# A change to a kernel

A Trainium2 kernel in raw Bass for eight cores. Each change is traced through the code before it is run; then its result is given, and at the end why.

## The inputs

From the reference program:

~~~python
kernel_name = 'mk_sandwich_d1_jaxref_1024_8283ee'
def setup_inputs(seed: int = 0):
    np.random.seed(seed)
    _w = jnp.asarray
    def _L0_attn_setup():
        import jax, jax.numpy as jnp
        import numpy as np
        D_MODEL = 1024
        N_HEADS = 16
        HEAD_DIM = 64
        WINDOW = 512
        ROPE_BASE = 10000.0
        def _rope_tables(L, hd, dtype):
            inv_freq = 1.0 / ROPE_BASE ** (jnp.arange(0, hd, 2, dtype=jnp.float32) / hd)
            freqs = jnp.arange(L, dtype=jnp.float32)[:, None] * inv_freq[None, :]
            cos = jnp.repeat(jnp.cos(freqs), 2, axis=-1).astype(dtype)
            sin = jnp.repeat(jnp.sin(freqs), 2, axis=-1).astype(dtype)
            return (cos, sin)
        def _rotate_half(x):
            x1 = x[..., ::2]
            x2 = x[..., 1::2]
            return jnp.stack((-x2, x1), axis=-1).reshape(x.shape)
        key = jax.random.key(seed)
        k1, k2, k3 = jax.random.split(key, 3)
        x = jax.random.normal(k1, (1, 4096, D_MODEL), jnp.float32)
        w_qkv = jax.random.normal(k2, (D_MODEL, 3 * D_MODEL), jnp.float32) * 0.02
        w_out = jax.random.normal(k3, (D_MODEL, D_MODEL), jnp.float32) * 0.02
        return {'x': x, 'w_qkv': w_qkv, 'w_out': w_out}
    _L0_attn_in = _L0_attn_setup()
    def _L0_ffn_setup():
        import jax, jax.numpy as jnp
        import numpy as np
        DIM = 1024
        def _reference_tuple_inner(x, W_r, W_k, W_v, mu_r, mu_k):
            B, T, C = x.shape
            x_prev = jnp.concatenate([jnp.zeros((B, 1, C), x.dtype), x[:, :-1, :]], axis=1)
            xr = mu_r * x + (1.0 - mu_r) * x_prev
            xk = mu_k * x + (1.0 - mu_k) * x_prev
            r = jax.nn.sigmoid(jnp.einsum('btc,dc->btd', xr, W_r))
            k = jnp.einsum('btc,dc->btd', xk, W_k)
            k_act = jnp.square(jax.nn.relu(k))
            out = r * jnp.einsum('btc,dc->btd', k_act, W_v)
            new_state = x[:, -1, :]
            return (out, new_state)
        key = jax.random.key(seed)
        ks = jax.random.split(key, 6)
        B, T, C = (8, 2048, DIM)
        x = jax.random.normal(ks[0], (B, T, C), dtype=jnp.float32)
        s = 1.0 / np.sqrt(C)
        W_r = jax.random.uniform(ks[1], (C, C), jnp.float32, -s, s)
        W_k = jax.random.uniform(ks[2], (C, C), jnp.float32, -s, s)
        W_v = jax.random.uniform(ks[3], (C, C), jnp.float32, -s, s)
        mu_r = jax.random.uniform(ks[4], (C,), jnp.float32)
        mu_k = jax.random.uniform(ks[5], (C,), jnp.float32)
        return {'x': x, 'W_r': W_r, 'W_k': W_k, 'W_v': W_v, 'mu_r': mu_r, 'mu_k': mu_k}
    _L0_ffn_in = _L0_ffn_setup()
    _d = {
        "L0_attn_x": _L0_attn_in["x"],
        "L0_attn_w_qkv": _L0_attn_in["w_qkv"],
        "L0_attn_w_out": _L0_attn_in["w_out"],
        "L0_ffn_W_r": _L0_ffn_in["W_r"],
        "L0_ffn_W_k": _L0_ffn_in["W_k"],
        "L0_ffn_W_v": _L0_ffn_in["W_v"],
        "L0_ffn_mu_r": _L0_ffn_in["mu_r"],
        "L0_ffn_mu_k": _L0_ffn_in["mu_k"],
    }
    _x0 = _d["L0_attn_x"]
    _d["L0_attn_x"] = jax.random.normal(jax.random.fold_in(jax.random.key(seed), 1), (4, 4096, 1024), dtype=_x0.dtype)
    del _x0
    return _d
~~~

## The kernel

This version passes the check below. Parts that the changes do not touch are left out, as marked.

~~~python
import numpy as np
import ml_dtypes
import concourse.bass as bass
import concourse.mybir as mybir
from concourse.bass_utils import run_bass_kernel_spmd
from contextlib import ExitStack
F32 = mybir.dt.float32
BF16 = mybir.dt.bfloat16
AF = mybir.ActivationFunctionType
ALU = mybir.AluOpType
AX = mybir.AxisListType
bfloat16 = ml_dtypes.bfloat16
D = 1024
NH = 16
HD = 64
EXT = 2560
NT = 20
QT0 = 3
NQ = NT - QT0
OUT_T = 2048
MASKV = -1e30
EPS = 1e-5
R = 6
XR = 5
RV = 6
PR = 4
TS = 16
SEMS = (
    "setup", "masks", "mask0", "mask1", "consts_on", "pzero", "wk", "wv", "wq", "wo", "wfk", "wfr", "wfv",
    "x0", "x1", "x2r", "x3", "x4", "tab0", "tab1", "tab2", "tab3", "spA", "spB",
    "mv1", "rstd1", "xln", "mm", "free0", "free1", "free2", "free3", "free6", "free7", "nat",
    "sc", "mx", "ex", "pt0", "pt1", "pt2", "pt3", "av", "oev",
    "mv2", "rstd2", "nb2", "t1n", "x2",
    "ld0", "ld1", "ld2", "res0", "res1", "res2", "res3", "res4", "res5", "mv3", "rstd3", "xl2", "mix", "relu", "sig", "mv4", "rstd4", "nb4", "t2", "ob", "store0", "store1", "store2", "store3", "store4", "store5",
)
MM_SLOT = {"x": -2, "k0": 1, "k1": 2, "q0": 3, "kt": 6, "q1": 6, "v0": 8, "qt": 9, "v1": 10, "ot": 40,
           "w0": 44, "w1": 47}
STEP_SLOT = {"xload": -23, "tabload": -20, "stats1": -9, "rstd1": -7, "norm1": -6, "stats2a": 45,
             "stats2b": 48, "rstd2": 48, "nb2": 50, "apply2": 51, "add2": 53, "spill": 53}
HEAD_SLOT = {
    0: {"xload": -30, "tabload": -30, "stats1": -14, "rstd1": -12, "norm1": -12, "x": -10,
        "k0": 34, "k1": 35, "kt": 38, "v0": 54, "v1": 61},
    1: {"xload": -29, "tabload": -25, "stats1": -13, "rstd1": -10, "norm1": -10, "x": -8,
        "k0": 37, "k1": 38, "kt": 39, "v0": 62, "v1": 63},
    2: {"xload": -28, "tabload": -24, "stats1": -8, "rstd1": -8, "norm1": -8, "x": -4,
        "k0": 39, "k1": 40, "kt": 42, "v0": 64, "v1": 66},
    3: {"xload": -27, "tabload": -20, "stats1": -7, "rstd1": -5, "norm1": -4, "x": 1,
        "k0": 42, "k1": 46, "kt": 49, "q0": 48, "q1": 49, "qt": 50, "v0": 67, "v1": 68},
}
S_OFF = 12
EX_LAG = 2
PT_LAG = 0
AV_LAG = 8
OEV_LAG = 9
F_OFF = 328
UNITS = ([("fk", i) for i in range(8)] +
         [("fr", 0), ("fr", 1), ("fr", 2), ("fr", 3), ("fv", 0), ("fv", 1), ("fr", 4), ("fr", 5),
          ("fv", 2), ("fv", 3), ("fr", 6), ("fr", 7), ("fv", 4), ("fv", 5), ("fv", 6), ("fv", 7)])
EARLY_SLOT = {"stats3": 54, "rstd3": 56, "norm3": 57, "tx": 59}
MASK_OFF = -8
PREP = 21
ITEM_STEP = 1
ITEM_SLOT = {"ld": -8, "stats3": -2, "rstd3": -1, "norm3": 0, "tx": 3}
MIX0 = 313
MIX0_STEP = 1
MIX_LEAD = 11
OUT_LAG = {"ff": 2, "rstd4": 2, "nb4": 3, "t2": 3, "ob": 6, "store": 14, "res": -5}
WF_SLOT = {"wfk": 303, "wfr": 323, "wfv": 318}
FULL_SLOT = 332
N_FIRST = -30
def slot_table():
    table = {}
    for t in range(NT):
        steps = {} if t < QT0 else {w: TS * t + off for w, off in {**MM_SLOT, **STEP_SLOT}.items()}
        steps.update(HEAD_SLOT.get(t, {}))
        for what, n in steps.items():
            table[(what, n)] = t
    for t in range(4, 8):
        table[("mask", TS * t + MASK_OFF)] = t
    for i in range(5):
        for what, off in EARLY_SLOT.items():
            table[(what, TS * (QT0 + i) + off)] = i
    for i in range(5, 17):
        sup, o = divmod(i - 1, 4)
        for what, off in ITEM_SLOT.items():
            table[(what, F_OFF + 24 * sup - PREP + ITEM_STEP * o + off)] = i
    for c in range(8):
        table[("mix", MIX0 + MIX0_STEP * c)] = c
        for sup in range(1, 4):
            table[("mix", F_OFF + 24 * sup - MIX_LEAD + c)] = 8 * sup + c
    for sup in range(4):
        for i, (kind, j) in enumerate(UNITS):
            n = F_OFF + 24 * sup + i
            table[(kind, n)] = 8 * sup + j
            if kind == "fv":
                table[("ff", n + OUT_LAG["ff"])] = 8 * sup + j
                if j % 2 == 1:
                    for what in ("rstd4", "nb4", "t2", "ob", "store", "res"):
                        table[(what, n + OUT_LAG[what])] = 4 * sup + j // 2
    for what, n in WF_SLOT.items():
        table[(what, n)] = 0
    return table
AT = slot_table()
N_LAST = max(max(n for what, n in AT), TS * (NT - 1) + S_OFF + 15 + max(AV_LAG, OEV_LAG)) + 1
def tile_at(n, what):
    return AT.get((what, n))
def mm_units():
    table, uses, count = {}, {}, 0
    for n in range(N_FIRST, N_LAST):
        for kind in list(MM_SLOT) + ["tx", "fk", "fr", "fv"]:
            t = tile_at(n, kind)
            if t is not None:
                if n < FULL_SLOT:
                    bank = 6 + count % 2
                else:
                    bank = (6, 7, 0, 1, 2, 3)[count % 6]
                table[(kind, t)] = (len(table), bank, uses.get(bank, 0))
                uses[bank] = uses.get(bank, 0) + 1
                count += 1
    return table
MMI = mm_units()
def mm_no(kind, t):
    return MMI[(kind, t)][0] + 1
def pair_no(t, p):
    return (t - QT0) * 8 + p
def head_at(n, lag):
    t, h = divmod(n - lag - S_OFF, TS)
    return (t, h) if QT0 <= t < NT else None
def head_no(t, h):
    return (t - QT0) * 16 + h
def group_no(t, g):
    return (t - QT0) * 4 + g
def rope_no(t, i):
    if t < QT0:
        return 2 * t + i
    return 6 + 4 * (t - QT0) + i
def build_nc():
    nc = bass.Bass("TRN2", target_bir_lowering=False)
    d_x = nc.dram_tensor("x_ext", [EXT, D], F32, kind="ExternalInput").ap()
    d_wqkv = nc.dram_tensor("wqkv", [D, 3 * D], F32, kind="ExternalInput").ap()
    d_wout = nc.dram_tensor("wout", [D, D], F32, kind="ExternalInput").ap()
    d_wr = nc.dram_tensor("wr", [D, D], F32, kind="ExternalInput").ap()
    d_wk = nc.dram_tensor("wk", [D, D], F32, kind="ExternalInput").ap()
    d_wv = nc.dram_tensor("wv", [D, D], F32, kind="ExternalInput").ap()
    d_tabs = nc.dram_tensor("tabs", [128, EXT], F32, kind="ExternalInput").ap()
    d_mus = nc.dram_tensor("mus", [128, 16], F32, kind="ExternalInput").ap()
    d_consts = nc.dram_tensor("consts", [128, 8], F32, kind="ExternalInput").ap()
    d_ident = nc.dram_tensor("ident", [128, 128], BF16, kind="ExternalInput").ap()
    d_mq = nc.dram_tensor("mq", [128, 5 * 640], BF16, kind="ExternalInput").ap()
    d_out = nc.dram_tensor("out", [OUT_T, D], F32, kind="ExternalOutput").ap()
    d_spill = nc.dram_tensor("x2spill", [NQ * 128, D], F32, kind="Internal").ap()
    es = ExitStack()
    S = {n: es.enter_context(nc.semaphore(n)) for n in SEMS}
    nums = sorted(h.num for h in S.values())
    rng = range(nums[0], nums[-1] + 1)
    assert len(nums) == len(rng)
    nc.all_engine_barrier()
    nc.gpsimd.dma_reset(rng)
    nc.gpsimd.sem_clear(rng)
    nc.all_engine_barrier()
    with es:
        consts = es.enter_context(nc.sbuf_tensor("sb_consts", [128, 8], F32))
        mus = es.enter_context(nc.sbuf_tensor("sb_mus", [128, 16], F32))
        ident = es.enter_context(nc.sbuf_tensor("sb_ident", [128, 128], BF16))
        wbig = es.enter_context(nc.sbuf_tensor("wbig", [128, 24 * 1024], BF16))
        CE = consts[:, 2:3]
        CH = consts[:, 3:4]
        def wslice(base, c, lo, n):
            return wbig[:, base * 8192 + c * 1024 + lo:base * 8192 + c * 1024 + lo + n]
        with ExitStack() as p1:
            def sb(name, shape, dt):
                return p1.enter_context(nc.sbuf_tensor(name, shape, dt))
# ... lines 173 to 180 left out
            kqnat = sb("kqnat", [128, 2048], BF16)
            x2T = sb("x2T", [128, 2 * 8 * 520], BF16)
            xr0 = sb("xr0", [128, 4096], BF16)
            xl2a = sb("xl2a", [128, 1024], BF16)
            sneg = sb("sneg", [128, 2 * 1280], F32)
            Pn = sb("Pn", [128, PR * 1280], BF16)
            PT = sb("PT", [128, PR * 1280], BF16)
            onat = sb("onat", [128, 1024], BF16)
            oTs = sb("oTs", [128, 1024], BF16)
            t1 = sb("t1", [128, 1024], F32)
            mqs = sb("mqs", [128, 3 * 640], BF16)
            nm = sb("nm", [128, 32], F32)
            rs = sb("rs", [128, 32], F32)
            rl = sb("rl", [128, 8], F32)
            st1 = sb("st1", [128, 32], F32)
            st2 = sb("st2", [128, 32], F32)
            st3 = sb("st3", [128, 32], F32)
            st4 = sb("st4", [128, 32], F32)
            PS = p1.enter_context(nc.psum_tensor("PS", [128, 4096], F32))
            PSf = PS.ap()
            PSb = PS.ap().bitcast(BF16)
            t1h = t1.ap().bitcast(BF16)
            xln = xll[:, 0:2048]
            xlt = xll[:, 2048:4096]
            tmpA = tmpAB[:, 0:1024]
            tmpB = tmpAB[:, 1024:2048]
            knat = kqnat[:, 0:1024]
            qnat = kqnat[:, 1024:2048]
            dch = xl2a
            qE = qEO[:, 0:2048]
            qO = qEO[:, 2048:4096]
            kaT = xll
            xk_half = (xb.ap().bitcast(BF16)[:, 0:4096], Pn[:, 0:4096])
            xr_half = (xr0[:, 0:4096], PT[:, 0:4096])
            ffb = sneg[:, 0:2048]
            kTf = kT.ap().bitcast(F32)
            rb = qEO.ap().bitcast(F32)
            vf = v_nat.ap().bitcast(F32)
            def mm_col(kind, t):
                return MMI[(kind, t)][1] * 512
            def empty_sem(kind, t):
                return S["free%d" % MMI[(kind, t)][1]]
            def empty_cnt(kind, t):
                return MMI[(kind, t)][2] + 1
            def wait_bank(pe, kind, t):
                bank, uses = MMI[(kind, t)][1:]
                if uses > 0:
                    pe.wait_ge(S["free%d" % bank], uses)
                elif bank < 4:
                    pe.wait_ge(S["mx"], NQ * 16)
            def xsem(t):
                return S[("x0", "x1", "x2r", "x3", "x4")[t % XR]]
            def ptsem(pr):
                return S["pt%d" % (pr % PR)]
            def tabsem(t):
                return S["tab%d" % (t % 4)]
            def spsem(t):
                return S["spA"] if t % 2 == 0 else S["spB"]
            def odd_even_cnt(t, first):
                return 16 * ((t - first) // 2 + 1)
            def x_tile(t):
                return xb[:, (t % XR) * 1024:(t % XR) * 1024 + 1024]
            def xlt_part(t, lo, n):
                if t < 2:
                    return t1h[:, t * 1024 + lo:t * 1024 + lo + n]
                if t < 4:
                    return (onat if t == 2 else oTs)[:, lo:lo + n]
                return xlt[:, (t % 2) * 1024 + lo:(t % 2) * 1024 + lo + n]
            def stat(tab, t, k, n):
                return tab[:, (t % 2) * 16 + k:(t % 2) * 16 + k + n]
            def s_pieces(t, base):
                pieces = []
                for kb in range(5):
                    if t == QT0 and kb == 0:
                        continue
                    col = base + kb * 128
                    slot = (t - 4 + kb) % R
                    if pieces:
                        kb0, col0, n0 = pieces[-1]
                        if col0 // 512 == col // 512 and (t - 4 + kb0) % R + n0 == slot:
                            pieces[-1] = (kb0, col0, n0 + 1)
                            continue
                    pieces.append((kb, col, 1))
                return pieces
            def x2_tile(i):
                if i < 5:
                    return x_tile(i + QT0)
                j = (i - 5) % 3
                return xb[:, 2048:3072] if j == 2 else tmpAB[:, j * 1024:(j + 1) * 1024]
            def xl2_part(i, lo, n):
                if i < 5:
                    return xl2a[:, lo:lo + n]
                return kqnat[:, (i % 2) * 1024 + lo:(i % 2) * 1024 + lo + n]
            def res_tile(g):
                return (kTf if g % 6 < 3 else vf)[:, (g % 3) * 1024:(g % 3) * 1024 + 1024]
            def stat2(tab, i, k, n):
                return tab[:, (i % 2) * 16 + k:(i % 2) * 16 + k + n]
            def spilled(eng, i):
                eng.wait_ge(spsem(i + QT0), odd_even_cnt(i + QT0, QT0))
            def sync_program(sync):
                for dst, src in ((consts, d_consts), (ident, d_ident), (mus, d_mus)):
                    sync.dma_start(out=dst[:], in_=src).then_inc(S["setup"], 16)
                for n in range(N_FIRST, N_LAST):
                    at = head_at(n, PT_LAG)
                    if at is not None and at[1] % 2 == 1:
                        pr = pair_no(at[0], at[1] // 2)
                        sync.wait_ge(S["ex"], 2 * pr + 2)
                        if pr >= PR:
                            sync.wait_ge(S["av"], pr - PR + 1)
                        b = (pr % PR) * 1280
                        sync.dma_start_transpose(out=bass.AP(PT, b, [[PR * 1280, 128], [128, 10], [1, 128]]),
                                                 in_=Pn[:, b:b + 1280]).then_inc(ptsem(pr), 16)
                    t = tile_at(n, "xload")
                    if t is not None:
                        if t >= XR:
                            if t - XR < QT0:
                                sync.wait_ge(S["xln"], t - XR + 1)
                            else:
                                sync.wait_ge(spsem(t - XR), odd_even_cnt(t - XR, QT0))
                            if 0 <= t - XR - QT0 < 5:
                                sync.wait_ge(S["xl2"], t - XR - QT0 + 1)
                        sync.dma_start(out=x_tile(t), in_=d_x[t * 128:(t + 1) * 128, :]).then_inc(xsem(t), 16)
                    if n == 44:
                        sync.wait_ge(S["wk"], 64)
                        sync.dma_start(out=mqs[:, 0:640], in_=d_mq[:, 2560:3200]).then_inc(S["masks"], 16)
                    t = tile_at(n, "mask")
                    if t is not None:
                        if t >= 6:
                            sync.wait_ge(S["mx"], head_no(t - 2, 15) + 1)
                        sync.dma_start(out=mqs[:, 640 * (1 + t % 2):640 * (2 + t % 2)],
                                       in_=d_mq[:, (t - 4) * 640:(t - 3) * 640]).then_inc(S["mask%d" % (t % 2)], 16)
                    t = tile_at(n, "tabload")
                    if t is not None:
                        if t >= 4:
                            done = "k1" if t - 4 < QT0 else "q1"
                            sync.wait_ge(empty_sem(done, t - 4), empty_cnt(done, t - 4))
                        sync.dma_start(out=tabs[:, (t % 4) * 128:(t % 4) * 128 + 128],
                                       in_=d_tabs[:, t * 128:(t + 1) * 128]).then_inc(tabsem(t), 16)
                    t = tile_at(n, "spill")
                    if t is not None:
                        sync.wait_ge(S["x2"], t - QT0 + 1)
                        sync.dma_start(out=d_spill[(t - 3) * 128:(t - 2) * 128, :], in_=x_tile(t)).then_inc(spsem(t), 16)
                    i = tile_at(n, "ld")
                    if i is not None:
                        spilled(sync, i)
                        if i < 7:
                            sync.wait_ge(S["nat"], rope_no(NT - 1, 3) + 1)
                        elif i == 7:
                            spilled(sync, 17 - QT0)
                        else:
                            sync.wait_ge(S["xl2"], i - 2)
                        sync.dma_start(out=x2_tile(i), in_=d_spill[i * 128:(i + 1) * 128, :]).then_inc(
                            S["ld%d" % ((i - 5) % 3)], 16)
                    g = tile_at(n, "res")
                    if g is not None:
                        spilled(sync, g + 1)
                        if g < 3:
                            sync.wait_ge(S["mx"], NQ * 16)
                        elif g < 6:
                            sync.wait_ge(S["av"], NQ * 8)
                        else:
                            sync.wait_ge(S["store%d" % (g % 6)], 16 * (g // 6))
                        sync.dma_start(out=res_tile(g), in_=d_spill[(g + 1) * 128:(g + 2) * 128, :]).then_inc(
                            S["res%d" % (g % 6)], 16)
                    g = tile_at(n, "store")
                    if g is not None:
                        sync.wait_ge(S["ob"], g + 1)
                        sync.dma_start(out=d_out[g * 128:(g + 1) * 128, :], in_=res_tile(g)).then_inc(
                            S["store%d" % (g % 6)], 16)
                for g in range(10, 16):
                    sync.wait_ge(S["store%d" % (g % 6)], 16 * (g // 6 + 1))
            def transposes(pe, kind, t, src, base):
                col = 2 * mm_col(kind, t)
                for c in range(8):
                    last = pe.transpose(PSb[:, col + c * 128:col + (c + 1) * 128],
                                        src[:, base + c * 128:base + (c + 1) * 128], ident[:])
                last.then_inc(S["mm"], 1)
            def product(pe, kind, t, base, lo):
                col = mm_col(kind, t)
                for c in range(8):
                    last = pe.matmul(PSf[:, col:col + 512], xlt_part(t, c * 128, 128),
                                     wslice(base, c, lo, 512), start=(c == 0), stop=(c == 7))
                last.then_inc(S["mm"], 1)
            def scores(pe, t, h):
                no = head_no(t, h)
                if h == 0:
                    pe.wait_ge(empty_sem("kt", t), empty_cnt("kt", t))
                    pe.wait_ge(empty_sem("qt", t), empty_cnt("qt", t))
                if no >= 2:
                    pe.wait_ge(S["mx"], no - 1)
                p, odd = divmod(h, 2)
                qq = qO if odd else qE
                qc = (t % 2) * 1024 + p * 128
                for kb, col, nb in s_pieces(t, odd * 1024):
                    kc = (p * R + (t - 4 + kb) % R) * 128
                    last = pe.matmul(PSf[:, col:col + nb * 128], qq[:, qc:qc + 128],
                                     kT[:, kc:kc + nb * 128], start=True, stop=True)
                last.then_inc(S["sc"], 1)
            def weighted(pe, t, p):
                pr = pair_no(t, p)
                g = p // 2
                first_kb = 1 if t == QT0 else 0
                pe.wait_ge(ptsem(pr), 16 * (pr // PR + 1))
                if p == 0:
                    pe.wait_ge(empty_sem("v1", t), empty_cnt("v1", t))
                if p % 2 == 0 and group_no(t, g) >= 2:
                    pe.wait_ge(S["oev"], group_no(t, g) - 1)
                for odd in range(2):
                    h = 2 * p + odd
                    col = 2048 + (g % 2) * 512 + (h % 4) * 64
                    for kb in range(first_kb, 5):
                        pc = (pr % PR) * 1280 + (odd * 5 + kb) * 128
                        vc = ((t - 4 + kb) % RV) * 1024 + h * 64
                        last = pe.matmul(PSf[:, col:col + 64], PT[:, pc:pc + 128], v_nat[:, vc:vc + 64],
                                         start=(kb == first_kb), stop=(kb == 4))
                last.then_inc(S["av"], 1)
            def tensor_program(pe):
                pe.wait_ge(S["setup"], 48)
                for n in range(N_FIRST, N_LAST):
                    t = tile_at(n, "x")
                    if t is not None:
                        wait_bank(pe, "x", t)
                        pe.wait_ge(S["xln"], t + 1)
                        transposes(pe, "x", t, xln, (t % 2) * 1024)
                    t = tile_at(n, "k0")
                    if t is not None:
                        if t == 0:
                            pe.wait_ge(S["wk"], 64)
                        wait_bank(pe, "k0", t)
                        pe.wait_ge(empty_sem("x", t), empty_cnt("x", t))
                        product(pe, "k0", t, 1, 0)
                    t = tile_at(n, "k1")
                    if t is not None:
                        wait_bank(pe, "k1", t)
                        product(pe, "k1", t, 1, 512)
                    t = tile_at(n, "q0")
                    if t is not None:
                        if t == QT0:
                            pe.wait_ge(S["wq"], 64)
                        wait_bank(pe, "q0", t)
                        product(pe, "q0", t, 0, 0)
                    t = tile_at(n, "kt")
                    if t is not None:
                        wait_bank(pe, "kt", t)
                        pe.wait_ge(S["nat"], rope_no(t, 1) + 1)
                        transposes(pe, "kt", t, knat, 0)
                    t = tile_at(n, "q1")
                    if t is not None:
                        wait_bank(pe, "q1", t)
                        product(pe, "q1", t, 0, 512)
                    t = tile_at(n, "v0")
                    if t is not None:
                        if t == 0:
                            pe.wait_ge(S["wv"], 64)
# ... lines 435 to 437 left out
                    if t is not None:
                        if t == QT0:
                            pe.wait_ge(S["consts_on"], 1)
                        wait_bank(pe, "qt", t)
                        pe.wait_ge(S["nat"], rope_no(t, 3) + 1)
                        transposes(pe, "qt", t, qnat, 0)
                    t = tile_at(n, "v1")
# ... lines 445 to 448 left out
                    if t is not None:
                        wait_bank(pe, "ot", t)
                        pe.wait_ge(S["oev"], group_no(t, 3) + 1)
                        transposes(pe, "ot", t, onat, 0)
                    for h, kind in enumerate(("w0", "w1")):
# ... lines 454 to 468 left out
                    at = head_at(n, AV_LAG)
                    if at is not None and at[1] % 2 == 1:
                        weighted(pe, at[0], at[1] // 2)
                    i = tile_at(n, "tx")
                    if i is not None:
                        wait_bank(pe, "tx", i)
                        pe.wait_ge(S["xl2"], i + 1)
                        col = 2 * mm_col("tx", i)
                        for c in range(8):
                            last = pe.transpose(PSb[:, col + c * 128:col + (c + 1) * 128], xl2_part(i, c * 128, 128),
                                                ident[:])
                        last.then_inc(S["mm"], 1)
                    u = tile_at(n, "fk")
                    if u is not None:
                        sup, j = divmod(u, 8)
                        if u == 0:
                            pe.wait_ge(S["wfk"], 64)
                        if j == 0:
                            pe.wait_ge(S["mix"], sup + 1)
                        wait_bank(pe, "fk", u)
                        col = mm_col("fk", u)
                        for c in range(8):
                            last = pe.matmul(PSf[:, col:col + 512], wslice(1, c, j * 128, 128),
                                             xk_half[sup % 2][:, c * 512:c * 512 + 512], start=(c == 0), stop=(c == 7))
                        last.then_inc(S["mm"], 1)
                    u = tile_at(n, "fr")
                    if u is not None:
                        sup, j = divmod(u, 8)
                        o, h = divmod(j, 2)
                        if u == 0:
                            pe.wait_ge(S["wfr"], 64)
                        wait_bank(pe, "fr", u)
                        col = mm_col("fr", u)
                        for c in range(8):
                            last = pe.matmul(PSf[:, col:col + 512],
                                             xr_half[sup % 2][:, c * 512 + o * 128:c * 512 + o * 128 + 128],
                                             wslice(0, c, h * 512, 512), start=(c == 0), stop=(c == 7))
                        last.then_inc(S["mm"], 1)
                    u = tile_at(n, "fv")
                    if u is not None:
                        sup, j = divmod(u, 8)
# ... lines 510 to 512 left out
                        if j == 0:
                            pe.wait_ge(empty_sem("fk", sup * 8 + 7), empty_cnt("fk", sup * 8 + 7))
                        wait_bank(pe, "fv", u)
                        col = mm_col("fv", u)
                        for c in range(8):
                            last = pe.matmul(PSf[:, col:col + 512], kaT[:, c * 512 + o * 128:c * 512 + o * 128 + 128],
                                             wslice(2, c, h * 512, 512), start=(c == 0), stop=(c == 7))
                        last.then_inc(S["mm"], 1)
            def rope(ve, kind, t, i):
                no = rope_no(t, i)
                base = mm_col(kind, t)
                toff = (no % 2) * 512
                tb = (t % 4) * 128
                if no >= 2:
                    ve.wait_ge(S["nat"], no - 1)
                ve.wait_ge(S["mm"], mm_no(kind, t))
                ve.tensor_tensor(bass.AP(tmpAB, toff, [[2048, 128], [64, 8], [32, 2], [1, 32]]),
# ... lines 530 to 535 left out
            def row_max(ve, t, h):
                no = head_no(t, h)
                lo = 128 if t == QT0 else 0
                mcol = (1 + t % 2 if 4 <= t <= 7 else 0) * 640
                ve.wait_ge(S["sc"], no + 1)
                if no == 0:
                    ve.wait_ge(S["masks"], 16)
                if 4 <= t <= 7 and h == 0:
                    ve.wait_ge(S["mask%d" % (t % 2)], 16 * (t // 2 - 1))
                if no >= 4:
                    ve.wait_ge(S["ex"], no - 3)
                col = (h % 2) * 1024
                dst = (no % 4) * 640
                ve.tensor_tensor_reduce(out=sneg[:, dst + lo:dst + 640], in0=PSf[:, col + lo:col + 640],
                                        in1=mqs[:, mcol + lo:mcol + 640], scale=-0.125, scalar=3e38,
                                        op0=ALU.add, op1=ALU.min,
                                        accum_out=nm[:, (t % 2) * 16 + h:(t % 2) * 16 + h + 1]).then_inc(S["mx"], 1)
            def stats3(ve, i):
                if i < 5:
                    ve.wait_ge(S["x2"], i + 1)
                else:
                    ve.wait_ge(S["ld%d" % ((i - 5) % 3)], 16 * ((i - 5) // 3 + 1))
                ve.bn_stats(stat2(st3, i, 0, 6), x2_tile(i)[:, 0:512])
                ve.bn_stats(stat2(st3, i, 6, 6), x2_tile(i)[:, 512:1024])
                ve.drain()
                ve.bn_aggr(stat2(st3, i, 12, 2), stat2(st3, i, 0, 12)).then_inc(S["mv3"], 1)
            def norm3(ve, i):
                ve.wait_ge(S["rstd3"], i + 1)
                if 1 <= i < 5:
                    ve.wait_ge(S["mm"], mm_no("tx", i - 1))
                elif i >= 7:
                    ve.wait_ge(S["mm"], mm_no("tx", i - 2))
                elif i >= 5:
                    ve.wait_ge(S["mm"], mm_no("qt", NT - 1))
                ve.tensor_scalar(xl2_part(i, 0, 1024), x2_tile(i), stat2(st3, i, 12, 1),
                                 stat2(st3, i, 14, 1), ALU.subtract, ALU.mult).then_inc(S["xl2"], 1)
            def mix_chunk(ve, u):
                sup, c = divmod(u, 8)
                cur = (sup % 2) * 4160
                if c == 0:
                    ve.wait_ge(empty_sem("tx", 4 + 4 * sup), empty_cnt("tx", 4 + 4 * sup))
                    if sup == 0:
                        spilled(ve, 15 - QT0)
# ... lines 579 to 588 left out
                    if sup >= 2:
                        ve.wait_ge(S["mm"], mm_no("fr", (sup - 2) * 8 + 7))
                d = dch[:, (c % 2) * 512:(c % 2) * 512 + 512]
                x = bass.AP(x2T, cur + c * 520 + 8, [[8320, 128], [1, 512]])
# ... lines 593 to 601 left out
            def ff_out(ve, u):
                g, h = divmod(u, 2)
                col = mm_col("fv", u)
                ve.wait_ge(S["mm"], mm_no("fv", u))
                ve.wait_ge(S["sig"], u + 1)
                if u == 0:
                    ve.wait_ge(S["ex"], NQ * 16)
                if h == 0 and g >= 2:
                    ve.wait_ge(S["ob"], g - 1)
                fo = (g % 2) * 1024 + h * 512
                ve.tensor_tensor(ffb[:, fo:fo + 512], PSf[:, col:col + 512],
                                 rb[:, (u % 4) * 512:(u % 4) * 512 + 512], ALU.mult).then_inc(empty_sem("fv", u), 1)
                ve.drain()
                ve.bn_stats(stat2(st4, g, 6 * h, 6), ffb[:, fo:fo + 512])
# ... lines 616 to 618 left out
            def vector_program(ve):
                for n in range(N_FIRST, N_LAST):
# ... lines 621 to 626 left out
                    at = head_at(n, OEV_LAG)
                    if at is not None and at[1] % 4 == 3:
                        t, h = at
                        g = h // 4
# ... lines 631 to 647 left out
                    if t is not None:
# ... lines 649 to 651 left out
                        ve.drain()
                        ve.bn_aggr(stat(st1, t, 12, 2), stat(st1, t, 0, 12)).then_inc(S["mv1"], 1)
                    t = tile_at(n, "norm1")
                    if t is not None:
                        ve.wait_ge(S["rstd1"], t + 1)
                        if t >= 2:
                            ve.wait_ge(S["mm"], mm_no("x", t - 2))
                        ve.tensor_scalar(xln[:, (t % 2) * 1024:(t % 2) * 1024 + 1024], x_tile(t), stat(st1, t, 12, 1),
                                         stat(st1, t, 14, 1), ALU.subtract, ALU.mult).then_inc(S["xln"], 1)
                    t = tile_at(n, "stats2a")
                    if t is not None:
# ... lines 663 to 692 left out
            def rstd_of(sc, tab, t, done):
                sc.activation(stat(tab, t, 14, 1), stat(tab, t, 13, 1), AF.Ln, bias=CE, scale=1.0)
                sc.drain()
                sc.activation(stat(tab, t, 14, 1), stat(tab, t, 14, 1), AF.Exp, bias=0.0, scale=CH).then_inc(S[done], 1)
            def exps(sc, t, h):
                no = head_no(t, h)
                pr = no // 2
                lo = 128 if t == QT0 else 0
                sc.wait_ge(S["mx"], no + 1)
                if no == 0:
                    sc.wait_ge(S["pzero"], 1)
                if h % 2 == 0 and pr >= PR:
                    sc.wait_ge(ptsem(pr), 16 * (pr // PR))
                if h == 0 and t >= QT0 + 2:
                    sc.wait_ge(S["oev"], group_no(t - 2, 3) + 1)
                src = (no % 4) * 640
                dst = (pr % PR) * 1280 + (h % 2) * 640
                hc = (t % 2) * 16 + h
                sc.activation(Pn[:, dst + lo:dst + 640], sneg[:, src + lo:src + 640], AF.Exp,
                              bias=nm[:, hc:hc + 1], scale=-1.0, accum_out=rs[:, hc:hc + 1]).then_inc(S["ex"], 1)
            def x2T_out(sc, i):
                col = 2 * mm_col("tx", i)
                sc.wait_ge(S["mm"], mm_no("tx", i))
                src = PSb[:, col:col + 1024].rearrange("p (c f) -> p c f", c=8)
                if i == 0:
                    dst = bass.AP(x2T, 7, [[8320, 128], [520, 8], [1, 1]])
                    src = src[:, :, 127:128]
                else:
                    sup, o = divmod(i - 1, 4)
                    if sup >= 2 and o == 0:
                        sc.wait_ge(S["mix"], sup - 1)
                    dst = bass.AP(x2T, (sup % 2) * 4160 + 8 + o * 128, [[8320, 128], [520, 8], [1, 128]])
                sc.activation(dst, src, AF.Copy).then_inc(empty_sem("tx", i), 1)
            def kact_out(sc, u):
                sup, j = divmod(u, 8)
                col = mm_col("fk", u)
                sc.wait_ge(S["mm"], mm_no("fk", u))
                sc.activation(PSf[:, col:col + 512], PSf[:, col:col + 512], AF.Relu).then_inc(S["relu"], 1)
                sc.wait_ge(S["relu"], u + 1)
                if sup > 0 and j == 0:
                    sc.wait_ge(S["mm"], mm_no("fv", sup * 8 - 1))
                sc.activation(kaT[:, j * 512:(j + 1) * 512], PSf[:, col:col + 512],
                              AF.Square).then_inc(empty_sem("fk", u), 1)
            def sig_out(sc, u):
                col = mm_col("fr", u)
                r = rb[:, (u % 4) * 512:(u % 4) * 512 + 512]
                sc.wait_ge(S["mm"], mm_no("fr", u))
                if u == 0:
                    sc.wait_ge(S["mx"], NQ * 16)
                if u >= 4:
                    sc.wait_ge(empty_sem("fv", u - 4), empty_cnt("fv", u - 4))
                sc.activation(r, PSf[:, col:col + 512], AF.Exp, bias=0.0, scale=-1.0).then_inc(empty_sem("fr", u), 1)
                sc.drain()
                sc.activation(r, r, AF.Ln, bias=1.0, scale=1.0)
                sc.drain()
                sc.activation(r, r, AF.Exp, bias=0.0, scale=-1.0).then_inc(S["sig"], 1)
            def scalar_program(sc):
                sc.wait_ge(S["setup"], 48)
                for n in range(N_FIRST, N_LAST):
# ... lines 752 to 767 left out
                    for h, kind in enumerate(("v0", "v1")):
                        t = tile_at(n, kind)
                        if t is not None:
                            col = mm_col(kind, t)
                            vc = (t % RV) * 1024 + h * 512
                            sc.wait_ge(S["mm"], mm_no(kind, t))
                            if h == 0 and t - RV >= QT0 - 4 and t >= RV and t - RV + 4 >= QT0:
                                sc.wait_ge(S["av"], pair_no(min(t - RV + 4, NT - 1), 7) + 1)
                            sc.activation(v_nat[:, vc:vc + 512], PSf[:, col:col + 512],
# ... lines 777 to 790 left out
                    for h, kind in enumerate(("w0", "w1")):
                        t = tile_at(n, kind)
                        if t is not None:
                            col = mm_col(kind, t)
                            sc.wait_ge(S["mm"], mm_no(kind, t))
                            if t > QT0 and h == 0:
                                sc.wait_ge(S["x2"], t - QT0)
                            sc.activation(t1[:, h * 512:h * 512 + 512], PSf[:, col:col + 512],
                                          AF.Copy).then_inc(empty_sem(kind, t), 1)
                    u = tile_at(n, "fk")
                    if u is not None:
                        kact_out(sc, u)
                    u = tile_at(n, "fr")
                    if u is not None:
                        sig_out(sc, u)
                    i = tile_at(n, "tx")
                    if i is not None:
                        x2T_out(sc, i)
                    t = tile_at(n, "rstd1")
                    if t is not None:
                        sc.wait_ge(S["mv1"], t + 1)
                        rstd_of(sc, st1, t, "rstd1")
                    t = tile_at(n, "rstd2")
                    if t is not None:
# ... lines 815 to 835 left out
            def weight_load(gp, dst, src, sem):
                for c in range(4):
                    gp.dma_start(out=dst[:, 2 * c:2 * c + 2, :], in_=src[:, 2 * c:2 * c + 2, :]).then_inc(S[sem], 16)
            def gpsimd_program(gp):
                big = wbig.ap().rearrange("p (m c f) -> p m c f", m=3, c=8)
                qkv = d_wqkv.rearrange("(c p) (m f) -> p m c f", p=128, m=3)
                gp.wait_ge(S["x1"], 16)
                weight_load(gp, big[:, 1], qkv[:, 1], "wk")
                weight_load(gp, big[:, 0], qkv[:, 0], "wq")
                weight_load(gp, big[:, 2], qkv[:, 2], "wv")
# ... lines 846 to 848 left out
                for n in range(N_FIRST, N_LAST):
                    for i, kind in ((0, "k0"), (1, "k1"), (2, "q0"), (3, "q1")):
                        t = tile_at(n, kind)
                        if t is not None:
                            no = rope_no(t, i)
                            toff = (no % 2) * 512
                            dst = knat if i < 2 else qnat
                            gp.wait_ge(empty_sem(kind, t), empty_cnt(kind, t))
                            if i == 0 and t > 0:
                                gp.wait_ge(S["mm"], mm_no("kt", t - 1))
                            if i == 2 and t > QT0:
                                gp.wait_ge(S["mm"], mm_no("qt", t - 1))
                            gp.tensor_tensor(dst[:, (i % 2) * 512:(i % 2) * 512 + 512], tmpA[:, toff:toff + 512],
                                             tmpB[:, toff:toff + 512], ALU.add).then_inc(S["nat"], 1)
                    t = tile_at(n, "add2")
                    if t is not None:
# ... lines 865 to 893 left out
def _prep_shared(inputs):
# ... lines 895 to 900 left out
    wq = w_qkv[:, 0:D][:, perm]
    wk = w_qkv[:, D:2 * D][:, perm]
    wv = w_qkv[:, 2 * D:3 * D]
    wqkv_p = np.ascontiguousarray(np.concatenate([wq, wk, wv], axis=1))
    wout = np.ascontiguousarray(inputs["L0_attn_w_out"], dtype=np.float32)
    wr = np.ascontiguousarray(inputs["L0_ffn_W_r"].T, dtype=np.float32)
# ... lines 907 to 911 left out
    ident = np.eye(128, dtype=bfloat16)
    return dict(wqkv=wqkv_p, wout=wout, wr=wr, wk=wkf, wv=wvf, mus=mus, ident=ident)
def _consts_for(half):
    consts = np.zeros((128, 8), np.float32)
    consts[:, 2] = EPS
    consts[:, 3] = -0.5
    return consts
def _tabs_for(pos):
    p = np.maximum(pos, 0).astype(np.float64)
    inv_freq = 1.0 / 10000.0 ** (np.arange(0, HD, 2, dtype=np.float64) / HD)
    fr = p[:, None] * inv_freq[None, :]
    cos = np.cos(fr)
    sin = np.sin(fr)
    t = np.zeros((EXT, 128), np.float32)
    t[:, 0:32] = cos
    t[:, 32:64] = cos
    t[:, 64:96] = -sin
    t[:, 96:128] = sin
    return t
def _tabs_sbufmajor(t):
    out = np.zeros((128, EXT), np.float32)
    for j in range(NT):
        out[:, j * 128:(j + 1) * 128] = t[j * 128:(j + 1) * 128, :]
    return out
def _mq_for(half):
    ii = np.arange(128)
    first = np.where(ii[None, :] >= ii[:, None] + 1, 0.0, MASKV).astype(np.float32)
    diag = np.where(ii[None, :] <= ii[:, None], 0.0, MASKV).astype(np.float32)
    out = np.zeros((128, 5, 640), np.float32)
    out[:, :, 0:128] = first[:, None, :]
    out[:, :, 512:640] = diag[:, None, :]
    if half == 0:
        for q in range(4):
            out[:, q, 0:(4 - q) * 128] = MASKV
    return out.reshape(128, 5 * 640).astype(bfloat16)
def kernel(L0_attn_x, L0_attn_w_qkv, L0_attn_w_out, L0_ffn_W_r, L0_ffn_W_k,
# ... lines 948 to 959 left out
    for core in range(8):
# ... lines 961 to 965 left out
        in_maps.append({
            "x_ext": x_ext,
            "wqkv": sh["wqkv"], "wout": sh["wout"],
            "wr": sh["wr"], "wk": sh["wk"], "wv": sh["wv"],
            "tabs": (tabs_o if half else tabs_e),
            "mus": sh["mus"], "consts": _consts_for(half),
# ... lines 972 to 977 left out
    for core in range(8):
# ... lines 979 to 982 left out
~~~

## The check

Each version is built for the chip and then run in the instruction-level simulator with its race detector on. The run must end, and the outputs must be finite and agree with the reference within bounds. A version can fail by a data race, a semaphore race, a deadlock, NaN or inf, wrong values, a read of memory that it has not written, or a refusal by the build. The simulator fills memory that was never written with NaN and refuses most reads of bytes that still belong to an earlier tile. The race detector takes semaphore waits and drains, with what follows from them, as order. Queue order serves between TensorE's matmuls and transposes, except in the row-tile case below; on another engine it does not order a compute instruction's write after an earlier compute instruction's read, whatever the distance. It also counts as data races, when nothing orders them, two engines on one PSUM bank and 32-partition quadrant, reads included; two matmuls from different row tiles of one tiling mode into one bank and quadrant; and two Pool instructions in which different Q7 cores both read or both write the same 16 partitions, the cores being counted from each operand's start partition. A wait on an engine's compute instruction covers its earlier compute instructions. Most reads of SBUF or PSUM bytes last written under another tensor's name are refused, padding included.

## Change 1, to the kernel above

~~~diff
--- before.py
+++ after.py
@@ -28,7 +28,7 @@
 SEMS = (
     "setup", "masks", "mask0", "mask1", "consts_on", "pzero", "wk", "wv", "wq", "wo", "wfk", "wfr", "wfv",
     "x0", "x1", "x2r", "x3", "x4", "tab0", "tab1", "tab2", "tab3", "spA", "spB",
-    "mv1", "rstd1", "xln", "mm", "free0", "free1", "free2", "free3", "free6", "free7", "nat",
+    "mv1", "rstd1", "xln", "mm", "free0", "free1", "free2", "free3", "free4", "free5", "free6", "free7", "nat",
     "sc", "mx", "ex", "pt0", "pt1", "pt2", "pt3", "av", "oev",
     "mv2", "rstd2", "nb2", "t1n", "x2",
     "ld0", "ld1", "ld2", "res0", "res1", "res2", "res3", "res4", "res5", "mv3", "rstd3", "xl2", "mix", "relu", "sig", "mv4", "rstd4", "nb4", "t2", "ob", "store0", "store1", "store2", "store3", "store4", "store5",
@@ -67,6 +67,7 @@
 OUT_LAG = {"ff": 2, "rstd4": 2, "nb4": 3, "t2": 3, "ob": 6, "store": 14, "res": -5}
 WF_SLOT = {"wfk": 303, "wfr": 323, "wfv": 318}
 FULL_SLOT = 332
+HEAD_END = 60
 N_FIRST = -30
 def slot_table():
     table = {}
@@ -104,13 +105,18 @@
 N_LAST = max(max(n for what, n in AT), TS * (NT - 1) + S_OFF + 15 + max(AV_LAG, OEV_LAG)) + 1
 def tile_at(n, what):
     return AT.get((what, n))
+HEAD_USES = {}
 def mm_units():
     table, uses, count = {}, {}, 0
+    HEAD_USES.clear()
     for n in range(N_FIRST, N_LAST):
         for kind in list(MM_SLOT) + ["tx", "fk", "fr", "fv"]:
             t = tile_at(n, kind)
             if t is not None:
-                if n < FULL_SLOT:
+                if n < HEAD_END:
+                    bank = (6, 7, 0, 1, 2, 3, 4, 5)[count % 8]
+                    HEAD_USES[bank] = uses.get(bank, 0) + 1
+                elif n < FULL_SLOT:
                     bank = 6 + count % 2
                 else:
                     bank = (6, 7, 0, 1, 2, 3)[count % 6]
@@ -226,8 +232,11 @@
                 bank, uses = MMI[(kind, t)][1:]
                 if uses > 0:
                     pe.wait_ge(S["free%d" % bank], uses)
-                elif bank < 4:
+                if bank < 4 and kind in ("tx", "fk", "fr", "fv") and uses == HEAD_USES.get(bank, 0):
                     pe.wait_ge(S["mx"], NQ * 16)
+            def wait_head(pe, bank):
+                if HEAD_USES.get(bank, 0) > 0:
+                    pe.wait_ge(S["free%d" % bank], HEAD_USES[bank])
             def xsem(t):
                 return S[("x0", "x1", "x2r", "x3", "x4")[t % XR]]
             def ptsem(pr):
@@ -299,6 +308,8 @@
                                 sync.wait_ge(spsem(t - XR), odd_even_cnt(t - XR, QT0))
                             if 0 <= t - XR - QT0 < 5:
                                 sync.wait_ge(S["xl2"], t - XR - QT0 + 1)
+                        if t == 4:
+                            sync.wait_ge(S["wk"], 64)
                         sync.dma_start(out=x_tile(t), in_=d_x[t * 128:(t + 1) * 128, :]).then_inc(xsem(t), 16)
                     if n == 44:
                         sync.wait_ge(S["wk"], 64)
@@ -369,6 +380,9 @@
                 if no >= 2:
                     pe.wait_ge(S["mx"], no - 1)
                 p, odd = divmod(h, 2)
+                if no < 2:
+                    wait_head(pe, 2 * odd)
+                    wait_head(pe, 2 * odd + 1)
                 qq = qO if odd else qE
                 qc = (t % 2) * 1024 + p * 128
                 for kb, col, nb in s_pieces(t, odd * 1024):
@@ -383,6 +397,8 @@
                 pe.wait_ge(ptsem(pr), 16 * (pr // PR + 1))
                 if p == 0:
                     pe.wait_ge(empty_sem("v1", t), empty_cnt("v1", t))
+                if p % 2 == 0 and group_no(t, g) < 2:
+                    wait_head(pe, 4 + g)
                 if p % 2 == 0 and group_no(t, g) >= 2:
                     pe.wait_ge(S["oev"], group_no(t, g) - 1)
                 for odd in range(2):
~~~

### Trace

**Step 1. The hunks in order.**
- `SEMS` gains `free4` and `free5`.
- `HEAD_END = 60` is added.
- `mm_units` sends units with n < 60 round banks (6,7,0,1,2,3,4,5) and records `HEAD_USES`.
- `wait_bank` waits on `mx` under a new condition, and `wait_head` is new.
- The sync `xload` of t=4 waits for `wk` >= 64.
- `scores` waits for head banks when no < 2.
- `weighted` waits for bank 4+g in groups 0 and 1.

**Step 2. Semaphores.** Can the two names break the setup? `len(nums) == len(rng)` needs contiguous numbers, and both names come from the same comprehension. The list stays under 100 names against the 256 on the core, of which some are reserved. `dma_reset` and `sem_clear` take the whole `rng`, so both start at zero.

**Step 3. Bank table by hand.** Slots under 60 come from `HEAD_SLOT` for t=0..3. The first unit of t=4 is x at 64-2=62. The count, unit and bank are:
- 0 x0→6, 1 x1→7, 2 x2→0, 3 x3→1
- 4 k0(0)→2, 5 k1(0)→3, 6 k0(1)→4, 7 k1(1)→5
- 8 kt0→6, 9 k0(2)→7, 10 kt1→0, 11 k1(2)→1
- 12 k0(3)→2, 13 kt2→3, 14 k1(3)→4, 15 q0(3)→5
- 16 kt3→6, 17 q1(3)→7, 18 qt3→0, 19 v0(0)→1

So `HEAD_USES` is 3 for banks 6, 7, 0 and 1, and 2 for banks 2, 3, 4 and 5. Then v1(0) at 61 is count 20, bank 6; x4 at 62 goes to bank 7; v0(1) at 62 goes to bank 6. The order of kinds within one n (for example k1(1) before kt0 at 38) is the order in `tensor_program`, so `mm_no` is unchanged.

**Step 4. Bank reuse inside the head.** Does each second writer wait for the reader? kt0 in bank 6 has uses=1 and waits for free6 >= 1, x0's evacuation. v0(0) in bank 1 waits for free1 >= 2, k1(2)'s. qt3 waits for free0 >= 2. The branch `if uses > 0` runs for every kind. The printed evacuations increment `empty_sem(kind, ...)`, which follows the table. The evacuations of x, kt and qt and the end of `rope` are in left-out lines. The printed waits for them also use `empty_sem`, so the count they must supply is clear, though their text is not visible.

**Step 5. Can different increments meet one `free` wait?** free1 is incremented for x3, k1(2) and v0(0), perhaps by two engines. The matmul of k1(2) waits for free1 >= 1, and that of v0(0) for free1 >= 2, so the increments form a chain. A wait for k1(2) (`tabload` of t=6, free1 >= 2) can only be met after both earlier increments. k0(3) waits for x3 as free1 >= 1. `tabload` of t=4 waits for free3 >= 1, k1(0); t=5 waits for free5 >= 1, k1(1); t=7 waits for free7 >= 3, q1(3). Each count equals uses+1.

**Step 6. First scores against head evacuations.** Even heads write columns from 0 to 639, banks 0 and 1; odd heads write 1024 to 1663, banks 2 and 3. At no=0 the waits are free0 >= 3 and free1 >= 3, covering qt3 and v0(0). At no=1 they are free2 >= 2 and free3 >= 2, covering k0(3) and kt2. `S_OFF` puts head (3,0) at n=60 with zero lag. The call itself is left out, but whichever slot it has, the `free` waits stand in front of the matmuls. No unit with n >= 60 goes to banks 0..5 until 332. From no=2 on, `pe.wait_ge(S["mx"], no - 1)` guards the pair as before. The two engines are never left unordered on a bank here.

**Step 7. Weighted sums.** The column 2048 + (g%2)*512 is bank 4 or 5. Group 0 waits for free4 >= 2, whose last head use is k1(3). Group 1, at p=2, waits for free5 >= 2, whose last is q0(3). Group 2 takes the existing `oev` wait, and bank 4 is already covered by group 0. This closes for both banks.

**Step 8. Does a new wait close a cycle?** Scores no=0 now needs v0(0), issued at n=54 after `wv`. `wv` is loaded by Pool after `x1` only, and x1's load is in sync slot -29. v0(0)'s scalar evacuation has slot 54, before any `exps` at n >= 62. The vector reads of k1(3) and q0(3) are at 46 and 48, before `row_max` at 60. Sync's `xload` of t=4 is at slot 64-23=41; it waits for four `wk` DMAs, which depend on nothing issued by sync after slot -29. The sync queue already waits on the same value at n=44. The vector `stats1` of t=4 at 55 just comes later. There is no cycle in the printed lines.

**Step 9. The `mx` guard in the tail.** The old guard took any kind on the first use; the new one takes only tx, fk, fr and fv. Can ot, w0 or w1 be first in banks 0..3? For t=19, ot is at 304+40=344, w0 at 348, w1 at 351. From 332 the units are fk 4..7 at 332..335, tx 5..8 at 334..337, and fr from 336. That is more than six units before 344, so all four banks get their first tail use from an accepted kind. At that use `uses` is 3, 3, 2, 2, equal to `HEAD_USES`, so the `mx` wait is issued, along with a satisfied `free` wait. Tail bank indices depend on `count` alone, which is unchanged.

**Step 10. Buffers once protected by the two-bank chain.** PE may now run up to eight units ahead. Does a source get overwritten? `xln` is guarded by `mm_no("x", t - 2)` in `norm1`. `xlt_part` is t1h for t=0,1, `onat` for 2 and `oTs` for 3, each written once in the head. `onat` is next written from groups whose `av` follows v1(2) on PE. t1 is next written after w0(3)'s `mm`, also later on PE. `tmpAB` halves are guarded by `nat` >= no-1. `knat` is guarded by `mm_no("kt", t - 1)`, and kt waits for `nat`. kT (R=6) and v_nat (RV=6) slots are fresh for t=0..3. st1 is reused under `mv1`, `rstd1` and the drain, none of which involves a bank.

**Step 11. PSUM contents.** x, kt and qt write 1024 BF16, 2048 bytes, one bank. The later scores use `start=True`, and weighted groups start each 64-column block, so stale `has_written` bits cannot add. The Trainium skill's PSUM page says a first matmul clears the bits of the whole bank and overwrites its outputs. For t=3, `row_max` reads from column 128, which the pieces kb=1..4 cover. All accesses stay in tensor PS.

**Step 12. Weighing.** The riskiest new access is scores no=0 over bank 1, where v0(0) was evacuated last. It is closed by `wait_head(pe, 2 * odd + 1)` with value 3. The tail guard is the next risk, closed by the kinds in slots 332..337. What remains is the unseen evacuation text and any left-out line naming a bank directly. The forecast is that the version passes.

Verdict before the run: it passes the check (chance of passing: 90 in 100).

### Result

The version failed with a data race.

~~~text
PsumBankConflict: PSUM bank conflict (core 0): DVE READ(PS) and the earlier PE WRITE(PS) both use PSUM bank 2, partitions 0-31, and nothing orders them: the earlier instruction is PE instruction #3776 and engine DVE is only synchronized with PE instructions through #3750.
Prior Instruction I-5375 :  PE Matmult out=[dt.float32@PS_set+1024:[[4096, 128], [1, 512]]] in=[dt.bfloat16@wout_b_set+7168:[[8192, 128], [1, 512]], dt.bfloat16@oTs_set+896:[[1024, 128], [1, 128]]] start_tensor_calc=False stop_tensor_calc=True tile_size=(128, 128) tile_position=(0, 0)  update:S[mm]++1
Current Instruction I-8194 : DVE TENSOR_TENSOR_REDUCE_ADD_MIN out=[dt.float32@sneg_set+1920:[[2560, 128], [1, 640]], dt.float32@nm_set+31:[[32, 128], [1, 1]]] in=[dt.float32@PS_set+1024:[[4096, 128], [1, 640]], dt.bfloat16@mqs_set:[[1920, 128], [1, 640]], 300000000000000000000000000000000000000, -0.125] isa_opcode=174 verify=True op_name=TENSOR_TENSOR_REDUCE_ADD_MIN rd1_en=True subdim=0 shape=CustomDveShape.TTSS imm2=0.0 row=1 perf_max=0 stateful=False 
~~~

## Trying a fix

The earlier access is a PE matmul into `PS_set+1024`, bank 2; `wout_b_set+7168` and `oTs_set+896` make it the last chunk of a `w0`. The current access is `row_max` of an odd tile's head 15 (`nm_set+31`), reading bank 2. Step 9 considered only t=19, but `w0` of t=18 has slot 288+44=332. The units before 332 number 120+51+16+30+5+4=226, and 226%6=4 selects bank 2. `MM_SLOT` kinds precede `fk`, so `w0` is the first tail user. The new kind test in `wait_bank` drops its `mx` wait, and head (19,15), at 331, may still be read. `w1` of t=18, count 231, likewise opens bank 1. A repair must guard every first tail use; the equality with `HEAD_USES` already excludes head units.

~~~diff
--- before.py
+++ after.py
@@ -233,5 +233,5 @@
                 if uses > 0:
                     pe.wait_ge(S["free%d" % bank], uses)
-                if bank < 4 and kind in ("tx", "fk", "fr", "fv") and uses == HEAD_USES.get(bank, 0):
+                if bank < 4 and uses == HEAD_USES.get(bank, 0):
                     pe.wait_ge(S["mx"], NQ * 16)
             def wait_head(pe, bank):
~~~

Head units have `uses` below `HEAD_USES`, and slots 60 to 331 use only banks 6 and 7, so the condition now holds exactly at the first tail use of banks 0 to 3. There `mx` >= 272 puts every `row_max` before the write. A cycle is the new risk, but the kernel before the change waited on the same value at the same units. A second fault hidden in left-out lines remains possible, though the run had already reached the last head. Chance of passing: 93 in 100.

The patched version passed the check.

The pass confirms that the missing `mx` wait was the fault; the patched version was not run on a chip. It cures the fault and gives up no part of the bank rotation in the head. "A repair must guard every first tail use" is too strong: `w0` comes first in PE's queue, so its wait covers the others, and adding "w0" to the tuple would also have put the wait there (not run). That the scores run "at 331" rests on a left-out call. That `w0` calls `wait_bank` stands in left-out lines too; the pass bears it out.

## Why change 1 failed

Before the change `elif bank < 4` caught the first use of a score bank for any kind, so `w0` waited until the vector engine had read all scores. The rule comes from the message and the Trainium skill's PSUM page. A chip can be harmed where the two accesses overlap: the page reports a collision error and wrong reads, and `w0` can also overwrite unread scores (not run).

The trace in hindsight. Step 9 went wrong. It asked "Can ot, w0 or w1 be first in banks 0..3?" and tested only t=19, with slots 344, 348 and 351. It listed the units from 332 as `fk`, `tx` and `fr`, and assumed without checking that t=18 had finished. `"w0": 44, "w1": 47` puts t=18 at 332 and 335, inside that window. Its claim that all four banks get their first tail use from an accepted kind is false.

The `w1` of t=18 also took a first tail use without the guard. Its order survived in the failing version because `fk` 4, unit 227 in bank 3, had already made PE wait for all of `mx`.

Step 12 then closed the tail guard by "the kinds in slots 332..337", repeating the error. Step 6 holds for the accesses it treats, the scores against the head evacuations and against `row_max`. The head table of step 3 recounts correctly.

To carry over. When a wait on a bank's first use is narrowed to certain unit kinds, list the units from the switch slot in issue order, earlier tiles' late stages included, and compute each bank from the running count, up to the first unit that keeps the wait. PE's queue order covers the units behind it when, as here, that wait counts the readers of all the banks.
